# A change to a kernel

A Trainium2 kernel in raw Bass. Each change is traced through the code before it is run; then its result is given, and at the end why.

## The inputs

From the reference program:

~~~python
kernel_name = 'mk_adj_resnorm_d1_adj_r2_44ead8'
_drawn_inputs = setup_inputs
def setup_inputs(seed: int=0):
    np.random.seed(seed)
    _w = jnp.asarray
    def _rec_inputs():
        import jax
        import jax.numpy as jnp
        _gk = jax.random.key(seed)
        x = -1.394e-06 + 0.9999 * jax.random.normal(jax.random.fold_in(_gk, 1), (4096, 256), jnp.float32)
        _a = jax.random.bernoulli(jax.random.fold_in(_gk, 2), 0.000976562, (4096, 4096))
        _a = jnp.logical_or(_a, jnp.swapaxes(_a, -1, -2))
        _a = jnp.logical_or(_a, jnp.eye(4096, dtype=bool))
        adj = _a
        return (x, adj)
    x, adj = _rec_inputs()
    def _L0_gnn_setup():
        import jax, jax.numpy as jnp
        import numpy as np
        import math
        N = 4096
        D_IN = 256
        LOCAL_D = 256
        GLOBAL_D = 256
        key = jax.random.key(seed)
        ks = jax.random.split(key, 16)
        s = 1.0 / math.sqrt(D_IN)
        adj = jax.random.bernoulli(ks[0], 0.01, (N, N))
        adj = adj | jnp.eye(N, dtype=bool)
        return {'adj_matrix': adj, 'x': jax.random.normal(ks[1], (N, D_IN), jnp.float32), 'masked_x': jax.random.normal(ks[2], (N, D_IN), jnp.float32), 'Wlq': jax.random.normal(ks[3], (D_IN, LOCAL_D), jnp.float32) * s, 'Wlk': jax.random.normal(ks[4], (D_IN, LOCAL_D), jnp.float32) * s, 'Wlv': jax.random.normal(ks[5], (D_IN, D_IN), jnp.float32) * s, 'blv': jax.random.normal(ks[6], (D_IN,), jnp.float32) * 0.01, 'Wgq': jax.random.normal(ks[7], (D_IN, GLOBAL_D), jnp.float32) * s, 'Wgk': jax.random.normal(ks[8], (D_IN, GLOBAL_D), jnp.float32) * s, 'Wgv': jax.random.normal(ks[9], (D_IN, D_IN), jnp.float32) * s, 'bgv': jax.random.normal(ks[10], (D_IN,), jnp.float32) * 0.01, 'Wes': jax.random.normal(ks[11], (D_IN, 1), jnp.float32) * s, 'Wev': jax.random.normal(ks[12], (D_IN, D_IN), jnp.float32) * s, 'bev': jax.random.normal(ks[13], (D_IN,), jnp.float32) * 0.01}
    _L0_gnn_all = _L0_gnn_setup()
    _L0_gnn_in = {k: v for k, v in _L0_gnn_all.items() if k in ('masked_x', 'Wlq', 'Wlk', 'Wlv', 'blv', 'Wgq', 'Wgk', 'Wgv', 'bgv', 'Wes', 'Wev', 'bev')}
    del _L0_gnn_all
    return {'x': x, 'adj': adj, 'L0_gnn_masked_x': _L0_gnn_in['masked_x'], 'L0_gnn_Wlq': _L0_gnn_in['Wlq'], 'L0_gnn_Wlk': _L0_gnn_in['Wlk'], 'L0_gnn_Wlv': _L0_gnn_in['Wlv'], 'L0_gnn_blv': _L0_gnn_in['blv'], 'L0_gnn_Wgq': _L0_gnn_in['Wgq'], 'L0_gnn_Wgk': _L0_gnn_in['Wgk'], 'L0_gnn_Wgv': _L0_gnn_in['Wgv'], 'L0_gnn_bgv': _L0_gnn_in['bgv'], 'L0_gnn_Wes': _L0_gnn_in['Wes'], 'L0_gnn_Wev': _L0_gnn_in['Wev'], 'L0_gnn_bev': _L0_gnn_in['bev']}
def setup_inputs(seed=0):
    import zlib
    import numpy as np
    out = dict(_drawn_inputs(seed))
    spreads = {}
    factors = {'L0_gnn_blv': 8.0,
     'L0_gnn_Wgq': 8.0,
     'L0_gnn_Wgk': 8.0,
     'L0_gnn_Wgv': 50.544,
     'L0_gnn_bgv': 64.0,
     'L0_gnn_bev': 64.0}
    for name, (base, spread) in spreads.items():
        noise = np.random.default_rng([zlib.crc32(name.encode()), seed]).standard_normal(out[name].shape)
        drawn = base * np.exp(spread * noise) if base else spread * noise
        out[name] = jnp.asarray(drawn.astype(out[name].dtype))
    for name, factor in factors.items():
        out[name] = (out[name] * factor).astype(out[name].dtype)
    return out
~~~

## The kernel

This version passes the check below. Parts that the changes do not touch are left out, as marked.

~~~python
import concourse.bass as bass
from concourse import mybir
from concourse.alu_op_type import AluOpType as ALU
from contextlib import ExitStack
FP32 = mybir.dt.float32
F32R = mybir.dt.float32r
U8 = mybir.dt.uint8
ACT = mybir.ActivationFunctionType
AX = mybir.AxisListType.X
P = 128
N = 4096
D = 256
DC = D // P
KT = N // P
QB = 256
NB = N // QB
QT = QB // P
GK = 4
GW = GK * QB
GB = KT // GK
RING = 11
NG = NB * GB
VW = D + 2
EW = D + 2
ES = 2
EO = D + 4
OW = D + 1
LAG_EXP = 9
LAG_PV = 10
STEPS = NG + LAG_PV
LW = 512
NL = N // LW
SCALE = 1.0 / 16.0
MASKED = -1e9
EPS = 1e-5
# ... lines 36 to 38 left out
def build(nc, x, xT, mxT, mx, mask, w, out):
    ctx = ExitStack()
    with ctx:
        def sb(name, shape, dt, to=ctx):
            return to.enter_context(nc.sbuf_tensor(name, shape, dt))
        def pb(name, shape, to=ctx):
            return to.enter_context(nc.psum_tensor(name, shape, FP32))
        def sem(name):
            return ctx.enter_context(nc.semaphore(name))
        q_dram = nc.dram_tensor("queries", (NB, P, DC, QB), FP32, kind="Internal").ap()
        e_dram = nc.dram_tensor("self_values", (NB, P, QT, EO), FP32, kind="Internal").ap()
# ... lines 50 to 53 left out
        g_val = sb("g_val", [P, OW], FP32)
        ident = sb("ident", [P, P], FP32)
        one = sb("one", [P, 4], FP32)
        consts = sb("consts", [P, 4], FP32)
# ... lines 58 to 60 left out
        q_loaded, q_hi_done, q_split = sem("q_loaded"), sem("q_hi_done"), sem("q_split")
# ... lines 62 to 68 left out
def prologue(nc, sb, pb, sem, xT, mxT, w, mask, q_dram, e_dram, k_hi, k_lo, v_hi, v_lo, g_val, ident, one, consts,
             q_raw, q_in, mask_in, q_loaded, q_hi_done, q_split, mask_loaded):
    WARM = 5
    XS = 4
    own = ExitStack()
    with own:
# ... lines 75 to 105 left out
        LB = LW // QB
# ... lines 107 to 122 left out
        VP = LW // P // 2
        VT = KT // 2
        LT = LW // P
        HL = NL // 2
# ... lines 127 to 132 left out
        def inner(i):
            return not isinstance(i, int) or i >= 0
        block = own.enter_context(nc.Block())
        @block.sync
        def _(sp):
            rows = "(c p) n -> p c n"
            xs = xT.rearrange("(c p) (l n) -> p l c n", p=P, n=LW)
            ms = mxT.rearrange("(c p) (l n) -> p l c n", p=P, n=LW)
            def wide(name):
                return w[name].rearrange("(a n) -> a n", a=1).broadcast_to([P, D])
            def square(name):
                return w[name].rearrange(rows, p=P)
            weights = {0: [(blv[:], wide("blv"), blv_in)],
                       1: [(wlq[:], square("WlqT"), lqk_in), (wlk[:], square("WlkT"), lqk_in)],
                       3: [(wgk[:], square("Wgk"), global_in), (wgq[:], square("WgqT"), global_in)],
                       4: [(wgv[:], square("Wgv"), global_in), (wev[:, :, ES:EW], square("Wev"), self_in)],
                       5: [(bgv[:], wide("bgv"), global_in), (wev[:, 0, 0:1], w["Wes"][0:P, :], self_in),
                           (wev[:, 1, 0:1], w["Wes"][P:D, :], self_in), (bev[:, ES:EW], wide("bev"), self_in)]}
            for i in range(NL):
                if i == XS:
                    sp.wait_ge(first_low, DC)
                if i > XS:
                    sp.wait_ge(key_lo, DC * (i - XS))
                sp.dma_start(stage[:, i % XS], xs[:, i]).then_inc(x_staged[i % XS], 16)
                for to, array, done in weights.get(i, []):
                    sp.dma_start(to, array).then_inc(done, 16)
            def load_m(i, h):
                if inner(i - 2):
                    sp.wait_ge(m_lo_done, i - 1)
                    held_apart(sp, i, sp_aside)
                else:
                    sp.wait_ge(key_lo, DC * (NL - XS + h))
                sp.dma_start(stage[:, h], ms[:, bass.ds(i, 1)].squeeze(1)).then_inc(m_staged[h], 16)
            def store(i):
                for n in range(2):
                    sp.wait_ge(q_taken, DC * i + n + 1)
                    held_apart(sp, i, sp_aside)
                    sp.dma_start(q_dram[bass.ds(LB * i, LB), :, n].rearrange("b p n -> p b n"),
                                 q_out[:, n].rearrange("p (b n) -> p b n", n=QB)).then_inc(q_stored[n], 16)
                    sp.wait_ge(e_done, LT * i + QT * (n + 1))
                    held_apart(sp, i, sp_aside)
                    sp.dma_start(e_dram[bass.ds(LB * i + n, 1)].squeeze(0), e_out[:, QT * n:QT * (n + 1)]).then_inc(e_stored[n], 16)
            load_m(0, 0)
            load_m(1, 1)
            with sp.Fori(1, HL) as u:
                for h in range(2):
                    load_m(2 * u + h, h)
                    store(2 * u - 2 + h)
            for n in range(2):
                sp.wait_ge(q_stored[n], 16 * (NL - 2))
            sp.dma_start(q_raw[:], q_dram[0]).then_inc(q_loaded, 16)
            sp.dma_start(mask_in[:, 0], mask[0, 0][:, 0:GW]).then_inc(mask_loaded[0], 16)
            sp.dma_start(mask_in[:, 1], mask[0, 0][:, GW:2 * GW]).then_inc(mask_loaded[1], 16)
            for i in range(NL - 2, NL):
                store(i)
# ... lines 188 to 244 left out
        def _(pool):
            nc.gpsimd.memset(one[:], 1.0).then_inc(tidy, 1)
            nc.gpsimd.memset(consts[:], -0.5).then_inc(tidy, 1)
            nc.gpsimd.memset(bev[:, 0:ES], 0.0).then_inc(tidy, 1)
            nc.gpsimd.memset(e_out[:, :, EW:EO], 1.0).then_inc(tidy, 1)
            nc.gpsimd.memset(g_val[:, D:OW], 1.0).then_inc(tidy, 1)
            nc.gpsimd.memset(ident[:], 1.0).then_inc(tidy, 1)
            pool.wait_ge(tidy, 6)
            nc.gpsimd.affine_select(ident[:], ident[:], [[-1, P]], ALU.is_equal, 0.0, base=0,
                                    channel_multiplier=1).then_inc(tidy, 1)
            for i in range(1, NL):
                for c in range(DC):
                    pool.wait_ge(key_hi, DC * i + c + 1)
                    at = slice(LW * i, LW * (i + 1))
                    nc.gpsimd.tensor_tensor(k_lo[:, c, at], stage[:, i % XS, c], k_hi[:, c, at], ALU.subtract).then_inc(key_lo, 1)
# ... lines 260 to 424 left out
def attention(nc, sb, pb, sem, x, mx, mask, out, q_dram, e_dram, k_hi, k_lo, v_hi, v_lo, g_val, ident, one, consts,
              q_raw, q_in, mask_in, q_loaded, q_hi_done, q_split, mask_loaded, last_stores):
    with ExitStack() as early:
        ring = sb("ring", [P, RING, GW], FP32, early)
    p_lo = sb("p_lo", [P, RING, GW], F32R)
    p_hi = sb("p_hi", [P, 2, GW], F32R)
    top = sb("top", [P, GW], FP32)
    total = sb("total", [P, QT, OW], FP32)
    e_in = sb("e_in", [P, QT, EO], FP32)
    mx_in = sb("mx_in", [P, QT, D], FP32)
    y_rows = sb("y_rows", [P, QT, D], FP32)
    tops = sb("tops", [P, 2, QT, 3], FP32)
    neg_max = sb("neg_max", [P, QT], FP32)
    part_w = sb("part_w", [P, QT, 3], FP32)
    rden = sb("rden", [P, QT], FP32)
    stats = sb("stats", [P, QT, 6], FP32)
    mean_var = sb("mean_var", [P, QT, 2], FP32)
    var_eps = sb("var_eps", [P, QT], FP32)
    rstd = sb("rstd", [P, QT], FP32)
    shift = sb("shift", [P, QT], FP32)
    s_ps = pb("s_ps", [P, 2, GW])
    o_ps = pb("o_ps", [P, QT, 512])
    turned = pb("turned", [P, 512])
    spread = pb("spread", [P, 512])
    mx_loaded, e_loaded, x_loaded, y_stored = sem("mx_loaded"), sem("e_loaded"), sem("x_loaded"), sem("y_stored")
    scores_ready, pv_done = sem("scores_ready"), sem("pv_done")
    slot_filled, masked, shifted = sem("slot_filled"), sem("masked"), sem("shifted")
    top_steps, top_turned, max_found, max_spread = sem("top_steps"), sem("top_turned"), sem("max_found"), sem("max_spread")
    exp_done, hi_ready = sem("exp_done"), sem("hi_ready")
    lo_ready = [sem("lo_even"), sem("lo_odd")]
    part_taken, part_added, self_made, base_made = sem("part_taken"), sem("part_added"), sem("self_made"), sem("base_made")
    tops_full, negmax_made, part_w_ready = sem("tops_full"), sem("negmax_made"), sem("part_w_ready")
    rden_made, merged, y_ready, stat_steps = sem("rden_made"), sem("merged"), sem("y_ready"), sem("stat_steps")
    rstd_steps, shift_ready, normed = sem("rstd_steps"), sem("shift_ready"), sem("normed")
    TOPS = GB + 1
    STAT = 2 * QT
    def first_of(t, n):
        return (t - n) // GB if t >= n and (t - n) % GB == 0 and (t - n) // GB < NB else None
    rows = "(b t p) d -> b p t d"
    x_rows, mx_rows, out_rows = (a.rearrange(rows, t=QT, p=P) for a in (x, mx, out))
    block = nc.Block()
    with block:
        @block.sync
        def _(sp):
            for done, count in last_stores:
                sp.wait_ge(done, count)
            def mask_group(g):
                if g < NG:
                    b, j = divmod(g, GB)
                    sp.wait_ge(masked, g - 1)
                    sp.dma_start(mask_in[:, g % 2], mask[b, j // 2][:, GW * (j % 2):GW * (j % 2 + 1)]).then_inc(mask_loaded[g % 2], 16)
            def rows_in(e):
                if e > 0:
                    sp.wait_ge(merged, QT * e)
                sp.dma_start(mx_in[:], mx_rows[e]).then_inc(mx_loaded, 16)
            def x_in(e):
                if e > 0:
                    sp.wait_ge(y_stored, 16 * e)
                sp.dma_start(y_rows[:], x_rows[e]).then_inc(x_loaded, 16)
            for b in range(NB + 3):
                mask_group(GB * b + 2)
                if 0 <= b - 3 < NB:
                    sp.wait_ge(normed, QT * (b - 2))
                    sp.dma_start(out_rows[b - 3], y_rows[:]).then_inc(y_stored, 16)
                if b + 1 < NB:
                    sp.wait_ge(q_split, b + 1)
                    sp.dma_start(q_raw[:], q_dram[b + 1]).then_inc(q_loaded, 16)
                mask_group(GB * b + 3)
                if 0 <= b - 2 < NB:
                    x_in(b - 2)
                mask_group(GB * b + 4)
                if 0 <= b - 1 < NB:
                    if b > 1:
                        sp.wait_ge(part_added, b - 1)
                    sp.dma_start(e_in[:], e_dram[b - 1]).then_inc(e_loaded, 16)
                mask_group(GB * b + 5)
                if 0 <= b - 1 < NB:
                    rows_in(b - 1)
                for j in range(6, GB + 2):
                    mask_group(GB * b + j)
            sp.wait_ge(y_stored, 16 * NB)
        @block.tensor
        def _(pe):
            def scores(g):
                b, j = divmod(g, GB)
                if j == 0:
                    pe.wait_ge(q_split, b + 1)
                if g > 1:
                    pe.wait_ge(masked, g - 1)
                for k in range(GK):
                    tile = GK * j + k
                    at = slice(P * tile, P * (tile + 1))
                    steps = [(c, a, h) for c in range(DC) for a, h in ((k_hi, 0), (k_hi, 1), (k_lo, 0))]
                    for n, (c, a, h) in enumerate(steps):
                        last = nc.tensor.matmul(s_ps[:, j % 2, QB * k:QB * (k + 1)], a[:, c, at], q_in[:, b % 2, h, c],
                                                start=(n == 0), stop=(n == len(steps) - 1))
                last.then_inc(scores_ready, 1)
            def turn_top(c):
                pe.wait_ge(top_steps, TOPS * (c + 1))
                for t in range(QT):
                    last = nc.tensor.transpose(turned[:, P * t:P * (t + 1)], top[:, P * t:P * (t + 1)], ident[:])
                last.then_inc(top_turned, 1)
            def spread_max(c):
                pe.wait_ge(max_found, c + 1)
                if c > 0:
                    pe.wait_ge(shifted, GB * c)
                for t in range(QT):
                    own = tops[:, c % 2, t, 0:1].broadcast_to([P, P])
                    last = nc.tensor.transpose(spread[:, P * t:P * (t + 1)], own, ident[:])
                last.then_inc(max_spread, 1)
            def weigh(p, half):
                c, i = divmod(p, GB)
                if half == 0:
                    pe.wait_ge(lo_ready[p % 2], p // 2 + 1)
                    if i == 0 and c > 0:
                        pe.wait_ge(part_taken, QT * c)
                for k in range(GK // 2 * half, GK // 2 * (half + 1)):
                    tile = GK * (p % GB) + k
                    for t in range(QT):
                        o = o_ps[:, t]
                        at = slice(QB * k + P * t, QB * k + P * (t + 1))
                        first = i == 0 and k == 0
                        final = i == GB - 1 and k == GK - 1
                        nc.tensor.matmul(o[:, 0:VW], p_hi[:, p % 2, at], v_hi[:, tile], start=first, stop=False)
                        nc.tensor.matmul(o[:, 0:D], p_hi[:, p % 2, at], v_lo[:, tile], start=False, stop=False)
                        last = nc.tensor.matmul(o[:, 0:VW], p_lo[:, p % RING, at], v_hi[:, tile], start=False, stop=final)
                if half == 1:
                    last.then_inc(pv_done, 1)
            for t in range(STEPS):
                if t < NG:
                    scores(t)
                chunk = t // GB - 1 if t % GB == 0 and 0 < t <= NG else None
                if chunk is not None:
                    turn_top(chunk)
                if t >= LAG_PV:
                    weigh(t - LAG_PV, 0)
                if chunk is not None:
                    spread_max(chunk)
                if t >= LAG_PV:
                    weigh(t - LAG_PV, 1)
        @block.vector
        def _(dve):
            def mask_scores(g):
                j = g % GB
                dve.wait_ge(scores_ready, g + 1)
                dve.wait_ge(slot_filled, g + 1)
                dve.wait_ge(mask_loaded[g % 2], 16 * (g // 2 + 1))
                nc.vector.copy_predicated(ring[:, g % RING], mask_in[:, g % 2],
                                          s_ps[:, j % 2]).then_inc(masked, 1)
            def running_max(g):
                c, i = divmod(g, GB)
                dve.wait_ge(masked, g + 1)
                if g == 1:
                    for done, count in last_stores:
                        dve.wait_ge(done, count)
                if i == 1:
                    nc.vector.tensor_tensor(top[:], ring[:, (g - 1) % RING], ring[:, g % RING], ALU.max).then_inc(top_steps, 1)
                else:
                    dve.wait_ge(top_steps, TOPS * c + i - 1)
                    nc.vector.tensor_tensor(top[:], top[:], ring[:, g % RING], ALU.max).then_inc(top_steps, 1)
            def fold_max(c):
                dve.wait_ge(top_steps, TOPS * c + GB - 1)
                nc.vector.tensor_tensor(top[:, 0:2 * QB], top[:, 0:2 * QB], top[:, 2 * QB:4 * QB],
                                        ALU.max).then_inc(top_steps, 1)
                dve.wait_ge(top_steps, TOPS * c + GB)
                nc.vector.tensor_tensor(top[:, 0:QB], top[:, 0:QB], top[:, QB:2 * QB], ALU.max).then_inc(top_steps, 1)
            def find_max(c):
                dve.wait_ge(top_turned, c + 1)
                nc.vector.tensor_reduce(tops[:, c % 2, :, 0], turned[:, 0:QB].rearrange("p (t k) -> p t k", t=QT),
                                        AX, ALU.max).then_inc(max_found, 1)
            def shift_scores(g):
                c, i = divmod(g, GB)
                if i == 0:
                    dve.wait_ge(max_spread, c + 1)
                s = ring[:, g % RING].rearrange("p (k q) -> p k q", q=QB)
                m = spread[:, 0:QB].unsqueeze(1).broadcast_to([P, GK, QB])
                nc.vector.tensor_tensor(s, s, m, ALU.subtract).then_inc(shifted, 1)
            def low_parts(g):
                dve.wait_ge(hi_ready, g + 1)
                nc.vector.tensor_tensor(p_lo[:, g % RING], ring[:, g % RING], p_hi[:, 1], ALU.subtract).then_inc(lo_ready[1], 1)
            def row_max(e):
                at = tops[:, e % 2]
                dve.wait_ge(e_loaded, 16 * (e + 1))
                nc.vector.tensor_copy(at[:, :, 1:3], e_in[:, :, 0:ES]).then_inc(tops_full, 1)
                dve.wait_ge(tops_full, e + 1)
                dve.wait_ge(max_found, e + 1)
                if e > 0:
                    dve.wait_ge(part_w_ready, QT * e)
                nc.vector.tensor_reduce(neg_max[:], at, AX, ALU.max, negate=True).then_inc(negmax_made, 1)
            def base(e):
                dve.wait_ge(self_made, QT * (e + 1))
                for t in range(QT):
                    nc.vector.scalar_tensor_tensor(e_in[:, t, ES:ES + OW], g_val[:], part_w[:, t, 2:3], e_in[:, t, ES:ES + OW],
                                                   ALU.mult, ALU.add).then_inc(base_made, 1)
            def add_part(c):
                dve.wait_ge(part_taken, QT * (c + 1))
                dve.wait_ge(base_made, QT * (c + 1))
                nc.vector.tensor_tensor(total[:], total[:], e_in[:, :, ES:ES + OW], ALU.add).then_inc(part_added, 1)
            def merge(e):
                dve.wait_ge(part_added, e + 1)
                nc.vector.reciprocal(rden[:], total[:, :, D]).then_inc(rden_made, 1)
                dve.wait_ge(rden_made, e + 1)
                dve.wait_ge(mx_loaded, 16 * (e + 1))
                for t in range(QT):
                    nc.vector.scalar_tensor_tensor(total[:, t, 0:D], total[:, t, 0:D], rden[:, t:t + 1], mx_in[:, t],
                                                   ALU.mult, ALU.max).then_inc(merged, 1)
            def moments(e):
                dve.wait_ge(merged, QT * (e + 1))
                dve.wait_ge(x_loaded, 16 * (e + 1))
                nc.vector.tensor_tensor(total[:, :, 0:D], total[:, :, 0:D], y_rows[:], ALU.add).then_inc(y_ready, 1)
                dve.wait_ge(y_ready, e + 1)
                for t in range(QT):
                    nc.vector.bn_stats(stats[:, t], total[:, t, 0:D]).then_inc(stat_steps, 1)
                dve.wait_ge(stat_steps, STAT * e + QT)
                if e > 0:
                    dve.wait_ge(rstd_steps, 2 * e)
                for t in range(QT):
                    nc.vector.bn_aggr(mean_var[:, t], stats[:, t]).then_inc(stat_steps, 1)
            def norm_shift(e):
                dve.wait_ge(stat_steps, STAT * (e + 1))
                dve.wait_ge(rstd_steps, 2 * (e + 1))
                if e > 0:
                    dve.wait_ge(normed, QT * e)
                nc.vector.scalar_tensor_tensor(shift[:], mean_var[:, :, 0], -1.0, rstd[:], ALU.mult, ALU.mult).then_inc(shift_ready, 1)
            for t in range(STEPS + 8):
                i = t % GB
                if i == 0 and 0 < t <= NG:
                    find_max(t // GB - 1)
                if t < NG:
                    mask_scores(t)
                    if i == GB - 1:
                        running_max(t)
                        fold_max(t // GB)
                if GB <= t < NG + GB:
                    shift_scores(t - GB)
                if LAG_EXP <= t < NG + LAG_EXP and (t - LAG_EXP) % 2 == 1:
                    low_parts(t - LAG_EXP)
                if t < NG and 0 < i < GB - 1:
                    running_max(t)
                if (e := first_of(t, GB + 9)) is not None:
                    base(e)
                if (e := first_of(t, GB + 11)) is not None:
                    add_part(e)
                    merge(e)
# ... lines 669 to 671 left out
                    row_max(e)
                if (e := first_of(t, GB + 15)) is not None:
                    norm_shift(e)
        @block.scalar
        def _(act):
            def queries_high(b):
                act.wait_ge(q_loaded, 16 * (b + 1))
                if b > 1:
                    act.wait_ge(scores_ready, GB * (b - 1))
                nc.scalar.activation(q_in[:, b % 2, 0], q_raw[:], ACT.Copy).then_inc(q_hi_done, 1)
            def exponentials(g):
                act.wait_ge(shifted, g + 1)
                nc.scalar.activation(ring[:, g % RING], ring[:, g % RING], ACT.Exp).then_inc(exp_done, 1)
                act.wait_ge(exp_done, g + 1)
                if g > 1:
                    act.wait_ge(pv_done, g - 1)
                nc.scalar.activation(p_hi[:, g % 2], ring[:, g % RING], ACT.Copy).then_inc(hi_ready, 1)
            def part_weights(e):
                act.wait_ge(negmax_made, e + 1)
                if e > 0:
                    act.wait_ge(base_made, QT * e)
                    act.wait_ge(part_taken, QT * e)
                for t in range(QT):
                    nc.scalar.activation(part_w[:, t], tops[:, e % 2, t], ACT.Exp, bias=neg_max[:, t:t + 1]).then_inc(part_w_ready, 1)
            def self_part(e):
                act.wait_ge(part_w_ready, QT * (e + 1))
                for t in range(QT):
                    own = e_in[:, t, ES:ES + OW]
                    nc.scalar.activation(own, own, ACT.Copy, scale=part_w[:, t, 1:2]).then_inc(self_made, 1)
            def take_part(c):
                act.wait_ge(pv_done, GB * (c + 1))
                act.wait_ge(part_w_ready, QT * (c + 1))
                if c > 0:
                    act.wait_ge(normed, QT * c)
                for t in range(QT):
                    nc.scalar.activation(total[:, t], o_ps[:, t, 0:OW], ACT.Copy,
                                         scale=part_w[:, t, 0:1]).then_inc(part_taken, 1)
            def normalise(e):
                act.wait_ge(shift_ready, e + 1)
                for t in range(QT):
                    nc.scalar.activation(y_rows[:, t], total[:, t, 0:D], ACT.Identity, bias=shift[:, t:t + 1],
                                         scale=rstd[:, t:t + 1]).then_inc(normed, 1)
            for t in range(STEPS + 8):
                if (e := first_of(t, GB + LAG_PV)) is not None:
                    take_part(e)
                if LAG_EXP <= t < NG + LAG_EXP:
                    exponentials(t - LAG_EXP)
                if (e := first_of(t, GB + 6)) is not None:
                    part_weights(e)
                    self_part(e)
                if (e := first_of(t, GB + 16)) is not None:
                    normalise(e)
                if t % GB == 4 and t // GB + 1 < NB:
                    queries_high(t // GB + 1)
        @block.gpsimd
        def _(pool):
            def fill(slot):
                nc.gpsimd.memset(ring[:, slot], MASKED).then_inc(slot_filled, 1)
            def queries_low(b):
                pool.wait_ge(q_hi_done, b + 1)
                nc.gpsimd.tensor_tensor(q_in[:, b % 2, 1], q_raw[:], q_in[:, b % 2, 0], ALU.subtract).then_inc(q_split, 1)
            def low_parts(g):
                pool.wait_ge(hi_ready, g + 1)
                nc.gpsimd.tensor_tensor(p_lo[:, g % RING], ring[:, g % RING], p_hi[:, 0], ALU.subtract).then_inc(lo_ready[0], 1)
            def refill(g):
                if g + RING < NG:
                    pool.wait_ge(pv_done, g + 1)
                    fill(g % RING)
            def inverse_std(e):
                pool.wait_ge(stat_steps, STAT * (e + 1))
                if e > 0:
                    pool.wait_ge(normed, QT * e)
                nc.gpsimd.tensor_scalar(var_eps[:], mean_var[:, :, 1], EPS, 1.0, ALU.add, ALU.mult).then_inc(rstd_steps, 1)
                pool.wait_ge(rstd_steps, 2 * e + 1)
                nc.gpsimd.tensor_tensor(rstd[:], var_eps[:], consts[:, 0:2], ALU.pow).then_inc(rstd_steps, 1)
            for slot in range(RING):
                fill(slot)
            for t in range(STEPS + 8):
                if LAG_PV < t <= NG + LAG_PV:
                    refill(t - LAG_PV - 1)
                if LAG_EXP <= t < NG + LAG_EXP and (t - LAG_EXP) % 2 == 0:
                    low_parts(t - LAG_EXP)
                if t % GB == 6 and t // GB + 1 < NB:
                    queries_low(t // GB + 1)
                if (e := first_of(t, GB + 14)) is not None:
                    inverse_std(e)
def kernel(**inputs):
    import numpy as np
    import concourse.bacc as bacc
    from concourse.bass_utils import run_bass_kernel_spmd
    nc = bacc.Bacc("TRN2", target_bir_lowering=False, num_devices=1)
    arrays = {}
    def given(name, a):
        a = np.ascontiguousarray(a)
        arrays["in_" + name] = a
        return nc.dram_tensor("in_" + name, a.shape, mybir.dt.from_np(a.dtype), kind="ExternalInput").ap()
# ... lines 768 to 777 left out
    out = nc.dram_tensor("result", (N, D), FP32, kind="ExternalOutput").ap()
# ... lines 779 to 782 left out
~~~

## The check

Each version is built for the chip and then run in the instruction-level simulator with its race detector on. The run must end, and the outputs must be finite and agree with the reference within bounds. A version can fail by a data race, a semaphore race, a deadlock, NaN or inf, wrong values, a read of memory that it has not written, or a refusal by the build. The simulator fills memory that was never written with NaN and refuses most reads of bytes that still belong to an earlier tile.

## Change 1, to the kernel above

~~~diff
--- before.py
+++ after.py
@@ -27,7 +27,6 @@
 OW = D + 1
 LAG_EXP = 9
 LAG_PV = 10
-STEPS = NG + LAG_PV
 LW = 512
 NL = N // LW
 SCALE = 1.0 / 16.0
@@ -435,13 +434,18 @@
     y_rows = sb("y_rows", [P, QT, D], FP32)
     tops = sb("tops", [P, 2, QT, 3], FP32)
     neg_max = sb("neg_max", [P, QT], FP32)
-    part_w = sb("part_w", [P, QT, 3], FP32)
+    part_w = sb("part_w", [P, 2, QT, 3], FP32)
     rden = sb("rden", [P, QT], FP32)
     stats = sb("stats", [P, QT, 6], FP32)
     mean_var = sb("mean_var", [P, QT, 2], FP32)
     var_eps = sb("var_eps", [P, QT], FP32)
     rstd = sb("rstd", [P, QT], FP32)
     shift = sb("shift", [P, QT], FP32)
+    end_rden = sb("end_rden", [P, QT], FP32)
+    end_stats = sb("end_stats", [P, QT, 6], FP32)
+    end_moments = sb("end_moments", [P, QT, 2], FP32)
+    end_var = sb("end_var", [P, QT], FP32)
+    end_rstd = sb("end_rstd", [P, QT], FP32)
     s_ps = pb("s_ps", [P, 2, GW])
     o_ps = pb("o_ps", [P, QT, 512])
     turned = pb("turned", [P, 512])
@@ -456,10 +460,26 @@
     tops_full, negmax_made, part_w_ready = sem("tops_full"), sem("negmax_made"), sem("part_w_ready")
     rden_made, merged, y_ready, stat_steps = sem("rden_made"), sem("merged"), sem("y_ready"), sem("stat_steps")
     rstd_steps, shift_ready, normed = sem("rstd_steps"), sem("shift_ready"), sem("normed")
+    half_shifted, half_exp_done, half_hi_ready, half_lo_ready = (sem("half_shifted"), sem("half_exp_done"),
+                                                                 sem("half_hi_ready"), sem("half_lo_ready"))
+    end_loaded, end_self_loaded, end_summed = sem("end_loaded"), sem("end_self_loaded"), sem("end_summed")
+    end_steps, end_rstd_made, end_rows, end_stored = sem("end_steps"), sem("end_rstd_made"), sem("end_rows"), sem("end_stored")
     TOPS = GB + 1
     STAT = 2 * QT
+    LB = NB - 1
+    HALVED = (0, GB * LB)
+    HW = GW // 2
+    halves = [slice(0, HW), slice(HW, GW)]
+    END_ROWS, END_SELF = (NG - LAG_PV - 1) % RING, (NG - LAG_PV) % RING
     def first_of(t, n):
         return (t - n) // GB if t >= n and (t - n) % GB == 0 and (t - n) // GB < NB else None
+    x_end, mx_end = (ring[:, END_ROWS, QT * D * n:QT * D * (n + 1)].rearrange("p (t d) -> p t d", d=D) for n in range(2))
+    e_end = ring[:, END_SELF, 0:QT * EO].rearrange("p (t d) -> p t d", d=EO)
+    sum_end = top[:, 0:QT * OW].rearrange("p (t d) -> p t d", d=OW)
+    def own_values(e):
+        return e_in if e < LB else e_end
+    def sums(e, t):
+        return o_ps[:, t] if e < LB else s_ps[:, 0, 512 * t:512 * (t + 1)]
     rows = "(b t p) d -> b p t d"
     x_rows, mx_rows, out_rows = (a.rearrange(rows, t=QT, p=P) for a in (x, mx, out))
     block = nc.Block()
@@ -481,44 +501,58 @@
                 if e > 0:
                     sp.wait_ge(y_stored, 16 * e)
                 sp.dma_start(y_rows[:], x_rows[e]).then_inc(x_loaded, 16)
-            for b in range(NB + 3):
+            def end_in():
+                sp.wait_ge(pv_done, NG - LAG_PV)
+                sp.dma_start(mx_end, mx_rows[LB]).then_inc(end_loaded, 16)
+                sp.dma_start(x_end, x_rows[LB]).then_inc(end_loaded, 16)
+                sp.wait_ge(pv_done, NG - LAG_PV + 1)
+                sp.dma_start(e_end, e_dram[LB]).then_inc(end_self_loaded, 16)
+            for b in range(NB + 2):
                 mask_group(GB * b + 2)
-                if 0 <= b - 3 < NB:
+                if b == NB:
+                    end_in()
+                if 0 <= b - 3 < LB:
                     sp.wait_ge(normed, QT * (b - 2))
                     sp.dma_start(out_rows[b - 3], y_rows[:]).then_inc(y_stored, 16)
                 if b + 1 < NB:
                     sp.wait_ge(q_split, b + 1)
                     sp.dma_start(q_raw[:], q_dram[b + 1]).then_inc(q_loaded, 16)
                 mask_group(GB * b + 3)
-                if 0 <= b - 2 < NB:
+                if 0 <= b - 2 < LB:
                     x_in(b - 2)
                 mask_group(GB * b + 4)
-                if 0 <= b - 1 < NB:
+                if 0 <= b - 1 < LB:
                     if b > 1:
                         sp.wait_ge(part_added, b - 1)
                     sp.dma_start(e_in[:], e_dram[b - 1]).then_inc(e_loaded, 16)
                 mask_group(GB * b + 5)
-                if 0 <= b - 1 < NB:
+                if 0 <= b - 1 < LB:
                     rows_in(b - 1)
                 for j in range(6, GB + 2):
                     mask_group(GB * b + j)
-            sp.wait_ge(y_stored, 16 * NB)
+            for t in range(QT):
+                sp.wait_ge(end_rows, t + 1)
+                sp.dma_start(out_rows[LB][:, t], x_end[:, t]).then_inc(end_stored, 16)
+            sp.wait_ge(y_stored, 16 * LB)
+            sp.wait_ge(end_stored, 16 * QT)
         @block.tensor
         def _(pe):
-            def scores(g):
+            def scores(g, k0=0, k1=GK):
                 b, j = divmod(g, GB)
-                if j == 0:
-                    pe.wait_ge(q_split, b + 1)
-                if g > 1:
-                    pe.wait_ge(masked, g - 1)
-                for k in range(GK):
+                if k0 == 0:
+                    if j == 0:
+                        pe.wait_ge(q_split, b + 1)
+                    if g > 1:
+                        pe.wait_ge(masked, g - 1)
+                for k in range(k0, k1):
                     tile = GK * j + k
                     at = slice(P * tile, P * (tile + 1))
                     steps = [(c, a, h) for c in range(DC) for a, h in ((k_hi, 0), (k_hi, 1), (k_lo, 0))]
                     for n, (c, a, h) in enumerate(steps):
                         last = nc.tensor.matmul(s_ps[:, j % 2, QB * k:QB * (k + 1)], a[:, c, at], q_in[:, b % 2, h, c],
                                                 start=(n == 0), stop=(n == len(steps) - 1))
-                last.then_inc(scores_ready, 1)
+                if k1 == GK:
+                    last.then_inc(scores_ready, 1)
             def turn_top(c):
                 pe.wait_ge(top_steps, TOPS * (c + 1))
                 for t in range(QT):
@@ -532,36 +566,60 @@
                     own = tops[:, c % 2, t, 0:1].broadcast_to([P, P])
                     last = nc.tensor.transpose(spread[:, P * t:P * (t + 1)], own, ident[:])
                 last.then_inc(max_spread, 1)
-            def weigh(p, half):
+            def weigh(p, k0, k1, tiles=range(QT)):
                 c, i = divmod(p, GB)
-                if half == 0:
+                if k0 == 0 and 0 in tiles:
+                    if p in HALVED:
+                        pe.wait_ge(half_lo_ready, HALVED.index(p) + 1)
+                    else:
+                        pe.wait_ge(lo_ready[p % 2], p // 2 + 1)
+                    if i == 0 and 0 < c < LB:
+                        pe.wait_ge(part_taken, QT * c)
+                    if i == 0 and c == LB:
+                        pe.wait_ge(masked, NG)
+                if k0 == GK // 2 and p in HALVED:
                     pe.wait_ge(lo_ready[p % 2], p // 2 + 1)
-                    if i == 0 and c > 0:
-                        pe.wait_ge(part_taken, QT * c)
-                for k in range(GK // 2 * half, GK // 2 * (half + 1)):
-                    tile = GK * (p % GB) + k
-                    for t in range(QT):
-                        o = o_ps[:, t]
+                for k in range(k0, k1):
+                    tile = GK * i + k
+                    for t in tiles:
+                        o = sums(c, t)
                         at = slice(QB * k + P * t, QB * k + P * (t + 1))
                         first = i == 0 and k == 0
                         final = i == GB - 1 and k == GK - 1
                         nc.tensor.matmul(o[:, 0:VW], p_hi[:, p % 2, at], v_hi[:, tile], start=first, stop=False)
                         nc.tensor.matmul(o[:, 0:D], p_hi[:, p % 2, at], v_lo[:, tile], start=False, stop=False)
                         last = nc.tensor.matmul(o[:, 0:VW], p_lo[:, p % RING, at], v_hi[:, tile], start=False, stop=final)
-                if half == 1:
-                    last.then_inc(pv_done, 1)
-            for t in range(STEPS):
-                if t < NG:
-                    scores(t)
-                chunk = t // GB - 1 if t % GB == 0 and 0 < t <= NG else None
-                if chunk is not None:
-                    turn_top(chunk)
-                if t >= LAG_PV:
-                    weigh(t - LAG_PV, 0)
-                if chunk is not None:
-                    spread_max(chunk)
-                if t >= LAG_PV:
-                    weigh(t - LAG_PV, 1)
+                return last
+            def weigh_all(p):
+                weigh(p, 0, GK // 2)
+                weigh(p, GK // 2, GK).then_inc(pv_done, 1)
+            for t in range(GB + 1):
+                scores(t)
+            scores(GB + 1, 0, GK // 2)
+            turn_top(0)
+            scores(GB + 1, GK // 2, GK)
+            spread_max(0)
+            for t in range(LAG_PV, NG):
+                scores(t)
+                if t % GB == 0:
+                    turn_top(t // GB - 1)
+                    weigh(t - LAG_PV, 0, GK // 2)
+                    spread_max(t // GB - 1)
+                    weigh(t - LAG_PV, GK // 2, GK).then_inc(pv_done, 1)
+                else:
+                    weigh_all(t - LAG_PV)
+            p = NG - LAG_PV
+            weigh(p, 0, GK // 2)
+            turn_top(LB)
+            weigh(p, GK // 2, GK - 1)
+            spread_max(LB)
+            weigh(p, GK - 1, GK).then_inc(pv_done, 1)
+            for p in range(NG - LAG_PV + 1, NG - 2):
+                weigh_all(p)
+            for t in range(QT):
+                for p in range(NG - 2, NG):
+                    last = weigh(p, 0, GK, (t,))
+                last.then_inc(end_summed, 1)
         @block.vector
         def _(dve):
             def mask_scores(g):
@@ -592,20 +650,38 @@
                 dve.wait_ge(top_turned, c + 1)
                 nc.vector.tensor_reduce(tops[:, c % 2, :, 0], turned[:, 0:QB].rearrange("p (t k) -> p t k", t=QT),
                                         AX, ALU.max).then_inc(max_found, 1)
+            def shift_columns(g, at, done):
+                s = ring[:, g % RING, at].rearrange("p (k q) -> p k q", q=QB)
+                m = spread[:, 0:QB].unsqueeze(1).broadcast_to([P, (at.stop - at.start) // QB, QB])
+                nc.vector.tensor_tensor(s, s, m, ALU.subtract).then_inc(done, 1)
             def shift_scores(g):
                 c, i = divmod(g, GB)
                 if i == 0:
                     dve.wait_ge(max_spread, c + 1)
-                s = ring[:, g % RING].rearrange("p (k q) -> p k q", q=QB)
-                m = spread[:, 0:QB].unsqueeze(1).broadcast_to([P, GK, QB])
-                nc.vector.tensor_tensor(s, s, m, ALU.subtract).then_inc(shifted, 1)
+                if g in HALVED:
+                    shift_columns(g, halves[0], half_shifted)
+                    shift_columns(g, halves[1], shifted)
+                else:
+                    shift_columns(g, slice(0, GW), shifted)
+            def low_columns(g, at, done):
+                nc.vector.tensor_tensor(p_lo[:, g % RING, at], ring[:, g % RING, at], p_hi[:, g % 2, at],
+                                        ALU.subtract).then_inc(done, 1)
             def low_parts(g):
-                dve.wait_ge(hi_ready, g + 1)
-                nc.vector.tensor_tensor(p_lo[:, g % RING], ring[:, g % RING], p_hi[:, 1], ALU.subtract).then_inc(lo_ready[1], 1)
+                if g in HALVED:
+                    dve.wait_ge(half_hi_ready, HALVED.index(g) + 1)
+                    low_columns(g, halves[0], half_lo_ready)
+                    dve.wait_ge(hi_ready, g + 1)
+                    low_columns(g, halves[1], lo_ready[g % 2])
+                else:
+                    dve.wait_ge(hi_ready, g + 1)
+                    low_columns(g, slice(0, GW), lo_ready[g % 2])
             def row_max(e):
                 at = tops[:, e % 2]
-                dve.wait_ge(e_loaded, 16 * (e + 1))
-                nc.vector.tensor_copy(at[:, :, 1:3], e_in[:, :, 0:ES]).then_inc(tops_full, 1)
+                if e < LB:
+                    dve.wait_ge(e_loaded, 16 * (e + 1))
+                else:
+                    dve.wait_ge(end_self_loaded, 16)
+                nc.vector.tensor_copy(at[:, :, 1:3], own_values(e)[:, :, 0:ES]).then_inc(tops_full, 1)
                 dve.wait_ge(tops_full, e + 1)
                 dve.wait_ge(max_found, e + 1)
                 if e > 0:
@@ -614,7 +690,8 @@
             def base(e):
                 dve.wait_ge(self_made, QT * (e + 1))
                 for t in range(QT):
-                    nc.vector.scalar_tensor_tensor(e_in[:, t, ES:ES + OW], g_val[:], part_w[:, t, 2:3], e_in[:, t, ES:ES + OW],
+                    own = own_values(e)[:, t, ES:ES + OW]
+                    nc.vector.scalar_tensor_tensor(own, g_val[:], part_w[:, e % 2, t, 2:3], own,
                                                    ALU.mult, ALU.add).then_inc(base_made, 1)
             def add_part(c):
                 dve.wait_ge(part_taken, QT * (c + 1))
@@ -646,23 +723,60 @@
                 if e > 0:
                     dve.wait_ge(normed, QT * e)
                 nc.vector.scalar_tensor_tensor(shift[:], mean_var[:, :, 0], -1.0, rstd[:], ALU.mult, ALU.mult).then_inc(shift_ready, 1)
-            for t in range(STEPS + 8):
+            def finish():
+                for t in range(QT):
+                    y = sum_end[:, t, 0:D]
+                    n = 7 * t
+                    dve.wait_ge(end_summed, t + 1)
+                    dve.wait_ge(base_made, QT * LB + t + 1)
+                    nc.vector.scalar_tensor_tensor(sum_end[:, t], sums(LB, t)[:, 0:OW], part_w[:, LB % 2, t, 0:1],
+                                                   e_end[:, t, ES:ES + OW], ALU.mult, ALU.add).then_inc(end_steps, 1)
+                    dve.wait_ge(end_steps, n + 1)
+                    nc.vector.reciprocal(end_rden[:, t:t + 1], sum_end[:, t, D:OW]).then_inc(end_steps, 1)
+                    dve.wait_ge(end_steps, n + 2)
+                    dve.wait_ge(end_loaded, 32)
+                    nc.vector.scalar_tensor_tensor(y, y, end_rden[:, t:t + 1], mx_end[:, t],
+                                                   ALU.mult, ALU.max).then_inc(end_steps, 1)
+                    dve.wait_ge(end_steps, n + 3)
+                    nc.vector.tensor_tensor(y, y, x_end[:, t], ALU.add).then_inc(end_steps, 1)
+                    dve.wait_ge(end_steps, n + 4)
+                    nc.vector.bn_stats(end_stats[:, t], y).then_inc(end_steps, 1)
+                    dve.wait_ge(end_steps, n + 5)
+                    nc.vector.bn_aggr(end_moments[:, t], end_stats[:, t]).then_inc(end_steps, 1)
+                    dve.wait_ge(end_steps, n + 6)
+                    nc.vector.tensor_scalar(end_var[:, t:t + 1], end_moments[:, t, 1:2], EPS, None, ALU.add).then_inc(end_steps, 1)
+                    dve.wait_ge(end_rstd_made, t + 1)
+                    nc.vector.tensor_scalar(x_end[:, t], y, end_moments[:, t, 0:1], end_rstd[:, t:t + 1],
+                                            ALU.subtract, ALU.mult).then_inc(end_rows, 1)
+            for t in range(NG):
                 i = t % GB
-                if i == 0 and 0 < t <= NG:
+                if t == GB:
+                    mask_scores(t)
+                    find_max(0)
+                    shift_scores(0)
+                    shift_scores(1)
+                    low_parts(0)
+                    continue
+                if i == 0 and t > 0:
                     find_max(t // GB - 1)
-                if t < NG:
-                    mask_scores(t)
-                    if i == GB - 1:
-                        running_max(t)
-                        fold_max(t // GB)
-                if GB <= t < NG + GB:
+                if t == NG - 1:
                     shift_scores(t - GB)
-                if LAG_EXP <= t < NG + LAG_EXP and (t - LAG_EXP) % 2 == 1:
+                mask_scores(t)
+                if i == GB - 1:
+                    running_max(t)
+                    fold_max(t // GB)
+                if GB < t < 2 * GB - 1:
+                    shift_scores(t - GB + 1)
+                if 2 * GB <= t < NG - 1:
+                    shift_scores(t - GB)
+                if t == GB + 1:
+                    low_parts(1)
+                if t >= LAG_EXP + 2 and (t - LAG_EXP) % 2 == 1:
                     low_parts(t - LAG_EXP)
-                if t < NG and 0 < i < GB - 1:
+                if 0 < i < GB - 1:
                     running_max(t)
-                if (e := first_of(t, GB + 9)) is not None:
-                    base(e)
+                if (e := first_of(t, GB + 9)) is not None or t == NG - 2:
+                    base(LB - 1 if e is None else e)
                 if (e := first_of(t, GB + 11)) is not None:
                     add_part(e)
                     merge(e)
@@ -672,6 +786,23 @@
                     row_max(e)
                 if (e := first_of(t, GB + 15)) is not None:
                     norm_shift(e)
+            g = GB * LB
+            find_max(LB)
+            shift_scores(g)
+            shift_scores(g + 1)
+            low_parts(g)
+            for g in range(GB * LB + 2, NG):
+                shift_scores(g)
+                low_parts(g - 1)
+                if g == GB * LB + 5:
+                    row_max(LB)
+            low_parts(NG - 1)
+            base(LB)
+            add_part(LB - 1)
+            merge(LB - 1)
+            moments(LB - 1)
+            norm_shift(LB - 1)
+            finish()
         @block.scalar
         def _(act):
             def queries_high(b):
@@ -679,6 +810,19 @@
                 if b > 1:
                     act.wait_ge(scores_ready, GB * (b - 1))
                 nc.scalar.activation(q_in[:, b % 2, 0], q_raw[:], ACT.Copy).then_inc(q_hi_done, 1)
+            def halved_exponentials(g):
+                n = HALVED.index(g)
+                s, hi = ring[:, g % RING], p_hi[:, g % 2]
+                act.wait_ge(half_shifted, n + 1)
+                nc.scalar.activation(s[:, halves[0]], s[:, halves[0]], ACT.Exp).then_inc(half_exp_done, 1)
+                act.wait_ge(half_exp_done, n + 1)
+                if g > 1:
+                    act.wait_ge(pv_done, g - 1)
+                nc.scalar.activation(hi[:, halves[0]], s[:, halves[0]], ACT.Copy).then_inc(half_hi_ready, 1)
+                act.wait_ge(shifted, g + 1)
+                nc.scalar.activation(s[:, halves[1]], s[:, halves[1]], ACT.Exp).then_inc(exp_done, 1)
+                act.wait_ge(exp_done, g + 1)
+                nc.scalar.activation(hi[:, halves[1]], s[:, halves[1]], ACT.Copy).then_inc(hi_ready, 1)
             def exponentials(g):
                 act.wait_ge(shifted, g + 1)
                 nc.scalar.activation(ring[:, g % RING], ring[:, g % RING], ACT.Exp).then_inc(exp_done, 1)
@@ -688,16 +832,17 @@
                 nc.scalar.activation(p_hi[:, g % 2], ring[:, g % RING], ACT.Copy).then_inc(hi_ready, 1)
             def part_weights(e):
                 act.wait_ge(negmax_made, e + 1)
-                if e > 0:
-                    act.wait_ge(base_made, QT * e)
-                    act.wait_ge(part_taken, QT * e)
-                for t in range(QT):
-                    nc.scalar.activation(part_w[:, t], tops[:, e % 2, t], ACT.Exp, bias=neg_max[:, t:t + 1]).then_inc(part_w_ready, 1)
+                if e > 1:
+                    act.wait_ge(base_made, QT * (e - 1))
+                    act.wait_ge(part_taken, QT * (e - 1))
+                for t in range(QT):
+                    nc.scalar.activation(part_w[:, e % 2, t], tops[:, e % 2, t], ACT.Exp,
+                                         bias=neg_max[:, t:t + 1]).then_inc(part_w_ready, 1)
             def self_part(e):
                 act.wait_ge(part_w_ready, QT * (e + 1))
                 for t in range(QT):
-                    own = e_in[:, t, ES:ES + OW]
-                    nc.scalar.activation(own, own, ACT.Copy, scale=part_w[:, t, 1:2]).then_inc(self_made, 1)
+                    own = own_values(e)[:, t, ES:ES + OW]
+                    nc.scalar.activation(own, own, ACT.Copy, scale=part_w[:, e % 2, t, 1:2]).then_inc(self_made, 1)
             def take_part(c):
                 act.wait_ge(pv_done, GB * (c + 1))
                 act.wait_ge(part_w_ready, QT * (c + 1))
@@ -705,24 +850,37 @@
                     act.wait_ge(normed, QT * c)
                 for t in range(QT):
                     nc.scalar.activation(total[:, t], o_ps[:, t, 0:OW], ACT.Copy,
-                                         scale=part_w[:, t, 0:1]).then_inc(part_taken, 1)
+                                         scale=part_w[:, c % 2, t, 0:1]).then_inc(part_taken, 1)
             def normalise(e):
                 act.wait_ge(shift_ready, e + 1)
                 for t in range(QT):
                     nc.scalar.activation(y_rows[:, t], total[:, t, 0:D], ACT.Identity, bias=shift[:, t:t + 1],
                                          scale=rstd[:, t:t + 1]).then_inc(normed, 1)
-            for t in range(STEPS + 8):
+            for t in range(NG + 1):
                 if (e := first_of(t, GB + LAG_PV)) is not None:
                     take_part(e)
-                if LAG_EXP <= t < NG + LAG_EXP:
+                if t == LAG_EXP:
+                    halved_exponentials(0)
+                if t > LAG_EXP:
                     exponentials(t - LAG_EXP)
                 if (e := first_of(t, GB + 6)) is not None:
                     part_weights(e)
                     self_part(e)
-                if (e := first_of(t, GB + 16)) is not None:
+                if (e := first_of(t, GB + 16)) is not None and t < NG:
                     normalise(e)
                 if t % GB == 4 and t // GB + 1 < NB:
                     queries_high(t // GB + 1)
+            halved_exponentials(GB * LB)
+            for g in range(GB * LB + 1, NG):
+                exponentials(g)
+                if g == GB * LB + 1:
+                    normalise(LB - 2)
+                if g == GB * LB + 2:
+                    take_part(LB - 1)
+                if g == GB * LB + 5:
+                    part_weights(LB)
+                    self_part(LB)
+            normalise(LB - 1)
         @block.gpsimd
         def _(pool):
             def fill(slot):
@@ -732,7 +890,7 @@
                 nc.gpsimd.tensor_tensor(q_in[:, b % 2, 1], q_raw[:], q_in[:, b % 2, 0], ALU.subtract).then_inc(q_split, 1)
             def low_parts(g):
                 pool.wait_ge(hi_ready, g + 1)
-                nc.gpsimd.tensor_tensor(p_lo[:, g % RING], ring[:, g % RING], p_hi[:, 0], ALU.subtract).then_inc(lo_ready[0], 1)
+                nc.gpsimd.tensor_tensor(p_lo[:, g % RING], ring[:, g % RING], p_hi[:, g % 2], ALU.subtract).then_inc(lo_ready[g % 2], 1)
             def refill(g):
                 if g + RING < NG:
                     pool.wait_ge(pv_done, g + 1)
@@ -746,15 +904,19 @@
                 nc.gpsimd.tensor_tensor(rstd[:], var_eps[:], consts[:, 0:2], ALU.pow).then_inc(rstd_steps, 1)
             for slot in range(RING):
                 fill(slot)
-            for t in range(STEPS + 8):
-                if LAG_PV < t <= NG + LAG_PV:
+            for t in range(NG + 1):
+                if t > LAG_PV:
                     refill(t - LAG_PV - 1)
-                if LAG_EXP <= t < NG + LAG_EXP and (t - LAG_EXP) % 2 == 0:
+                if t > LAG_EXP and ((t - LAG_EXP) % 2 == 0 or t == NG):
                     low_parts(t - LAG_EXP)
                 if t % GB == 6 and t // GB + 1 < NB:
                     queries_low(t // GB + 1)
                 if (e := first_of(t, GB + 14)) is not None:
                     inverse_std(e)
+            inverse_std(LB - 1)
+            for t in range(QT):
+                pool.wait_ge(end_steps, 7 * (t + 1))
+                nc.gpsimd.tensor_tensor(end_rstd[:, t:t + 1], end_var[:, t:t + 1], consts[:, 0:1], ALU.pow).then_inc(end_rstd_made, 1)
 def kernel(**inputs):
     import numpy as np
     import concourse.bacc as bacc
~~~

### Trace

1. Hunks in order.
- `STEPS` goes.
- `part_w` becomes `[P, 2, QT, 3]`; five small `end_*` tiles are added.
- Eleven semaphores are added, plus views: `x_end`/`mx_end` in ring slot 117 % 11 = 7, `e_end` in slot 8, `sum_end` in `top`, chunk 15's sums in `s_ps[:, 0]`.
- SP: `end_in`, chunk-15 traffic apart, two row stores.
- PE: `scores` and `weigh` take k ranges; new schedule.
- DVE: halved shift and low parts, new loop, tail, `finish`.
- ACT: halved exponentials, two-deep `part_w`, tail.
- Pool: low parts by parity plus group 119, `inverse_std(14)`, two `pow` calls.

2. Constants: NG=128, GB=8, LB=15, HALVED=(0,120), HW=512. `ring` is allocated in `early`, which closes before `p_lo` of equal size, so `p_lo` probably occupies the same bytes. Each slot must then be treated as busy until PE has weighed it.

3. Space. Keys 65536, values 33024+32768, small constants 1572, `q_raw` 2048, `q_in` 8192, byte masks 2048, shared ring 45056, `p_hi` 8192, `top` 4096, four row buffers 8232, statistics 176: 210940 bytes. Some declarations are hidden and are inferred from use. Growth is 24+8+48+16+8+8 = 112, giving 211052 against about 212,800. Rounding small tiles to 32 bytes still fits.

4. Coverage of shifts. t=8 does 0 and 1; t=9..14 does 2..7; t=15 none; t=16..126 does 8..118; t=127 does 119; the tail does 120..127. Each group occurs once.

5. Coverage of low parts. DVE: 0 at t=8, 1 at t=9, then 3,5..117 at even t=12..126. Pool: 2,4..118 at t=11..127, and 119 at t=128. DVE tail: 120..127. Complete.

6. Can two producers of `lo_ready[1]` satisfy PE's wait wrongly? Group 119 (Pool) needs count 60, and DVE's 121 might come first. DVE needs `hi_ready` 122; ACT gives it after `pv_done` >= 120, which means group 119 was weighed behind count 60. The same chain orders 0/2 through `pv_done` >= 1, and 118/120 through `pv_done` >= 119. The hand-overs are ordered.

7. Start. PE issues scores 0..8 and half of 9 (needs `masked` 8, from DVE t=7), then `turn_top(0)` on `top_steps` 9. DVE t=8 masks group 8, finds the max, and waits `max_spread` 1. PE finishes scores 9 and spreads. DVE shifts halves 0 and 1 of group 0, then group 1; ACT at t=9 needs `half_shifted` 1 and returns `half_hi_ready` 1. Nothing there needs group 9 masked. PE at t=10 needs `masked` 9, which exists. No cycle.

8. Middle, t=16. `find_max(1)` needs `turn_top(1)`, behind scores 16 and `masked` 15. `weigh(6)` needs Pool's group 6, available from t=15; `spread_max(1)` needs `shifted` 8, reached at t=14. Flow continues.

9. Late main loop. `base(14)` is pulled to t=126 and waits `self_made` 30. ACT t=126 supplies it after `exponentials(117)` and `negmax_made` 15. The trigger of `row_max` is left out. If it lay at t=126 or later for chunk 14, `base` would precede it and hang. ACT's trigger at GB+6 and the tail's placement after group 125 suggest GB+5, thus t=125; the printed lines do not prove it. SP loads `e_in` 14 after `part_added` 14, from DVE t=123, so that load does not block.

10. t=127 and beyond. Pool's refill 116 gives `slot_filled` 128 after `inverse_std(13)`; its moments belong to a hidden trigger that must precede t=127, consistent with Pool t=126. PE then weighs half of 118 (Pool t=127), turns the top at `top_steps` 144, and spreads at `max_found` 16 and `shifted` 120. `pv_done` becomes 119.

11. Tail. ACT's 120 needs `pv_done` 119. Exponentials(121) need 120, hence Pool's 119, whose exponentials need only 118. `normalise(13)` uses `shift_ready` 14 from t=127; `take_part(14)` then has `normed` 28 and `pv_done` 120. Exponentials(127) need 126, supplied by `weigh_all(125)`. Groups 126 and 127 never increment `pv_done`, and no wait exceeds 126.

12. Ring slots 7 and 8. Last holders are 117 and 118; `refill` stops at g=116. `end_in` waits `pv_done` 118 for slot 7 and 119 for slot 8. Those counts follow PE's reads and the `lo_ready` waits after DVE, ACT and Pool. SP reaches b=16 after `merged` 28, with no dependence on the tail. Safe even with `p_lo` aliased.

13. PSUM reuse. Group 120 writes `s_ps[:, 0]` only after `masked` 128, so group 126 has been read. Tile t is 512 fp32, one 2 KiB bank. The Trainium skill's page on PSUM says `first_mm` clears a whole bank per quadrant; each tile's group has its own bank and starts once. While DVE reads tile 0 after `end_summed` 1, PE writes tile 1's bank. ACT's `take_part(14)` reads `o_ps`, which chunk 15 leaves alone.

14. `part_w` two deep. `part_weights(15)` writes half 1, last used by 13; it waits `base_made` 28 and `part_taken` 28, both covering 13. `neg_max` reuse is held by `part_w_ready` 30.

15. Tail of DVE and SP. `row_max(15)` waits `end_self_loaded`; ACT's scaling gives `self_made` 32, then `base_made` 32. `moments(14)` needs `x_loaded` 240: SP stores chunk 13 on `normed` 28, then loads. Pool's `inverse_std(14)` gives `rstd_steps` 30. ACT's `normalise(14)` gives `normed` 30 for the last ordinary store.

16. `finish`. `sum_end` overwrites `top` after `find_max(15)` saw the transpose complete. Steps 1..7 each wait for their predecessor; Pool waits 7(t+1), and DVE cannot add the next count until `end_rstd_made`. `end_loaded` 32 demands both transfers in full. The first operation takes one PSUM tensor and one SBUF tensor, legal on VectorE. The arithmetic is (o·w0 + own)/den, max, add, (y−mean)·rstd, equal to the old path. Pool touches SBUF only. Each stored row waits `end_rows`, and `end_stored` 32 closes the program.

17. Weighing. No fault appears. The riskiest access is the DMA into ring slots 7 and 8, closed by `sp.wait_ge(pv_done, NG - LAG_PV)` and its successor; next is `s_ps` reuse, closed by `pe.wait_ge(masked, NG)`. Residual risk is the hidden `row_max` trigger against the early `base(14)`. The forecast is a pass.

Verdict before the run: it passes the check (chance of passing: 88 in 100).

### Result

The version passed the check.

## Why change 1 passed

A near version failed with a data race:

~~~text
RaceCondition: Single-core race (core 0)
WRITE(ring) without proper synchronization with prior op WRITE(p_lo) which is Pool instruction #256, but this WRITE is only synchronized with Pool instructions through #252. The current op is SDMA packets on HWDGE queue of SP (qSPDynamicHW) engines 0,1,2,3,4,5,6,7,8,9,10,11,12,13,14,15 (#260 on engine 0).
Prior Instruction I-11239 :  PL TensorTensor wait:S[hi_ready]>=119 out=[dt.float32r@p_lo_set+8192:[[11264, 128], [1, 1024]]] in=[dt.float32@ring_set+8192:[[11264, 128], [1, 1024]], dt.float32r@p_hi_set:[[2048, 128], [1, 1024]]] op=AluOpType.subtract  update:S[lo_even]++1
[cut]
~~~

From that version to this one (the hunks that bear on the fault; 4 others are left out):

~~~diff
--- before.py
+++ after.py
@@ -470,5 +471,5 @@
     HW = GW // 2
     halves = [slice(0, HW), slice(HW, GW)]
-    END_ROWS, END_SELF = (NG - LAG_PV) % RING, (NG - LAG_PV + 1) % RING
+    END_ROWS, END_SELF = (NG - LAG_PV - 1) % RING, (NG - LAG_PV) % RING
     def first_of(t, n):
         return (t - n) // GB if t >= n and (t - n) % GB == 0 and (t - n) // GB < NB else None
~~~

The easiest place to break is the reuse of ring slots for the last chunk's rows. `END_ROWS` is (128 − 10 − 1) % 11 = 7 and `END_SELF` is 118 % 11 = 8, so their last holders are groups 117 and 118. `sp.wait_ge(pv_done, NG - LAG_PV)` waits for 118, which means groups 0 to 117 are weighed. The next wait, for 119, covers group 118 before the load into slot 8.

The near version had `END_ROWS, END_SELF = (NG - LAG_PV) % RING, (NG - LAG_PV + 1) % RING`, slots 8 and 9, under the same waits. Its first load, allowed at 118, hit slot 8, still used by group 118. The message names that group's Pool subtract: it waits `hi_ready` >= 119 and writes `p_lo_set+8192`, and 8 × 1024 = 8192. The load was synchronised only through Pool instruction #252, and the subtract is #256. A `ring` write racing a `p_lo` write also shows that the two tensors share bytes.

The deciding rule comes from the code and the message: a DMA may overwrite a slot that other engines use only after a wait or a barrier that covers that slot's last group.

The trace in hindsight. The forecast was right. Step 12 decided it: slot 7 is freed by `pv_done` 118 and slot 8 by 119, with `p_lo` treated as the same bytes. The near version's message settles the "probably" of step 2, because it reports a `ring` write against a `p_lo` write. The pass settles, for the simulator, step 9's doubt about the left-out `row_max` trigger before `base(14)`, and step 10's left-out trigger of `moments`. Step 3 inferred left-out declarations; its sum recounts to 210940 and 211052, and the build accepted the kernel. The order of loads and slot users on a chip is not run; it rests on the semaphore waits in the code.

To carry over. When a change loads tail data into slots of a ring in use, compute each slot's last group and check that the wait before the load counts that group, along with every tensor that shares the slot's bytes.
